# A change to a kernel

A Trainium2 kernel in raw Bass. Each change is traced through the code before it is run; then its result is given, and at the end why.

## The inputs

From the reference program:

~~~python
kernel_name = 'mk_metaformer_d1_conv_nhwc256_r4_10b186'
~~~

The reference program's inputs, by name, type and shape:

~~~text
x: float32 [32, 16, 16, 64]
L0_conv_w_q: float32 [1, 1, 64, 256]
L0_conv_w_k: float32 [1, 1, 64, 256]
L0_conv_w_v: float32 [1, 1, 64, 256]
L0_conv_w_local: float32 [3, 3, 256, 256]
L0_conv_b_local: float32 [256]
L0_conv_w_out: float32 [1, 1, 256, 64]
L0_conv_b_out: float32 [64]
L0_ffn_Wg: float32 [64, 8]
L0_ffn_bg: float32 [8]
L0_ffn_W1: float32 [8, 64, 256]
L0_ffn_b1: float32 [8, 256]
L0_ffn_W2: float32 [8, 256, 64]
L0_ffn_b2: float32 [8, 64]
~~~

## The kernel

This version passes the check below. Parts that the changes do not touch are left out, as marked.

~~~python
import itertools
import numpy as np
import concourse.bass as bass
from concourse import mybir
from contextlib import ExitStack
F32 = mybir.dt.float32
F16 = mybir.dt.float16
U32 = mybir.dt.uint32
ACT = mybir.ActivationFunctionType
ALU = mybir.AluOpType
AX = mybir.AxisListType
B, HI, WI, C = 32, 16, 16, 64
HEADS, DK, WSZ = 8, 32, 8
HC = HEADS * DK
E, HID = 8, 256
P = 128
WT = WSZ * WSZ
NT = B * HI * WI // P
TG = 4
NG = NT // TG
GT = TG * P
IG = GT // (HI * WI)
PAIRS = HEADS // 2
TAPS = 9
PADW = WI + 4
PADH = HI + 2
KH = HID // P
BT = 2 * TG
CLS = E * (E - 1) // 2
CAP = NT * P
DYN = NT - 1
BLOCKS = CLS + DYN
NOROW = NT * P
ROW = 2 * C + 4
# ... lines 35 to 37 left out
REC = R_B2 + C // 2
SLOTS = 22
REACH = 6
LANES = 16
GANG = 4
EPS_C, EPS_T = 1e-6, 1e-5
SCALE = DK ** -0.5
XS = 16.0
WS = 16.0
def at(g, per, extra):
    return g * per + extra
def sh(g, d):
    return g + d
def real(g):
    return 0 <= g < NG
def is_step(g, s):
    return g == s
def tile(g, u):
    return sh(g, u // TG), u % TG
def idx(g, per, extra=0):
    return at(g, per, extra)
def wait(eng, sem, value):
    if value > 0:
        eng.wait_ge(sem, value)
def steps(body, first, last):
    for s in range(first, last + 1):
        body(s)
TP = (TAPS + 1) // 2
QT = NT // 4
LOADS = (0, QT // 2, QT, 2 * QT, 3 * QT, NT)
LAST = NG + 3
BATCH = [(2 * b, 2) for b in range(NG // 2)]
NB = len(BATCH)
LATE = NG // 2 - 3
SHARED = NG // 2 - 2
def stats_slot(b):
    return 4 * (BATCH[b][0] + BATCH[b][1] + 1) + 2
STEADY = dict(norm=(1, 2, 3), halves=(4, 5, 6, 7), low=(6, 8), turned=9, xs=10, gate=11, gate_out=11, logits=11, top=(12, 12),
              index=(13, 13), classes=(13, 14), tanh=15, ranks=15, ranks_out=15, weights=16, place=17,
              send=(18, 19, 20, 21, 22, 23, 24, 25))
PLANS = {b: STEADY for b in range(3)}
PLANS[3] = dict(STEADY, send=(18, 19, 20, 20, 21, 21, 22, 22))
PLANS[4] = dict(STEADY, top=(12, 12), index=(12, 12), classes=(13, 13), tanh=14, ranks=14, ranks_out=14, weights=15, place=15,
                send=(16, 16, 17, 17, 18, 18, 18, 18))
PLANS[5] = dict(norm=(2, 2, 3), halves=(4, 4, 5, 5), low=(5, 6), turned=7, xs=7, gate=8, gate_out=8, logits=9, top=(10, 10),
                index=(10, 10), classes=(10, 10), tanh=12, ranks=12, ranks_out=12, weights=13, place=13, send=(18,) * 8)
PLANS[6] = dict(norm=(1, 4), power=2, halves=(6, 6, 7, 7), low=(7, 8), turned=9, xs=9, gate=10, gate_out=10, logits=10, top=(11, 11),
                index=(11, 11), classes=(11, 11), tanh=11, ranks=11, ranks_out=11, weights=12, place=12, send=(13,) * 8)
PLANS[7] = dict(norm=(0, 1), power=1, halves=(2, 2, 3, 3), low=(3, 3), turned=4, xs=5, gate=5, gate_out=5, logits=5, top=(6, 6),
                index=(6, 6), classes=(6, 6), tanh=7, ranks=7, ranks_out=7, weights=7, place=7, send=(8,) * 8)
def parts(b, step, g, u):
    slots = PLANS[b].get(step, ())
    return [k for k, slot in enumerate(slots if isinstance(slots, tuple) else (slots,)) if stats_slot(b) + slot == 4 * g + u]
def due(step, g, u):
    return [(b, k) for b in range(NB) for k in parts(b, step, g, u)]
EARLY = 5
FIRST = TG * (BATCH[EARLY][0] + BATCH[EARLY][1]) - CLS
REST = DYN - FIRST
HEAD = 7
TABLE = FIRST + 5
def full_of(j):
    if j < FIRST:
        return j
    return j - CLS if j >= FIRST + CLS else None
def block_of(d):
    return d if d < FIRST else d + CLS
PAIR_OF = list(itertools.combinations(range(E), 2))
def groups(b):
    return range(BATCH[b][0], BATCH[b][0] + BATCH[b][1])
def tiles_of(b):
    return range(TG * BATCH[b][0], TG * (BATCH[b][0] + BATCH[b][1]))
def program(nc, x, w_qk, w_vh, w_v, w_local, b_local, w_out, b_out, wg, bg, w1, b2, w2b1, cst, cst16, rows_hbm, out):
    ctx = ExitStack()
    with ctx:
        def sb(name, shape, dt=F32):
            return ctx.enter_context(nc.sbuf_tensor(name, shape, dt))
        def sem(name):
            return ctx.enter_context(nc.semaphore(name))
# ... lines 116 to 166 left out
        tmp = sb("tmp", [P, 2, TG, C])
        g32 = tmp[:].rearrange("p b t c -> p (b t c)")
        vp = sb("vp", [P, 4, BT])
        vs = sb("vs", [P, 4, BT])
        nm = sb("nm", [P, NT])
        half_pow = sb("half_pow", [P, BT])
        xn2 = sb("xn2", [P, 2, TG, C])
        gx = sb("gx", [P, 2, BT, 2, E])
        xs2 = sb("xs2", [P, BT * P], F16)
        lg = sb("lg", [P, BT, E])
        top = sb("top", [P, BT, 8])
        topi = sb("topi", [P, BT, 8], U32)
        pair = sb("pair", [P, 2, BT])
        gs = sb("gs", [P, 3, BT])
        th = sb("th", [P, BT])
        cid = sb("cid", [P, BT])
        oh = sb("oh", [P, BT + 1, CLS], F16)
        rk = sb("rk", [P, BT + 1, CLS])
        pr_ = sb("pr_", [P, BT, CLS])
        cnt = sb("cnt", [P, CLS])
        posu = sb("posu", [P, NT], U32)
        tbl = sb("tbl", [P, 9, CLS])
        took = sb("took", [P, CLS])
        full = sb("full", [P, CLS])
        past = sb("past", [P, CLS], U32)
# ... lines 192 to 203 left out
        x1 = rowb[:, :, C:2 * C]
        def records(flat, first, count):
            return [flat[:, first + k * 2 * REC:first + (k + 1) * 2 * REC].rearrange("p (x r) -> p x r", x=2) for k in range(count)]
        zf = zs[:].rearrange("p b t a c -> p (b t a c)")
# ... lines 208 to 220 left out
        RING = len(wcur)
        SENT_FROM = RING - 10
        banks = [ctx.enter_context(nc.psum_tensor(f"bank{i}", [P, 512], F32)) for i in range(8)]
# ... lines 224 to 287 left out
        stats2_ready = sem("stats2_ready")
        ln2_step = sem("ln2_step")
        ln2_ready = sem("ln2_ready")
        high2_ready = sem("high2_ready")
        half2_ready = sem("half2_ready")
        norm2_ready = sem("norm2_ready")
        xt2_done = sem("xt2_done")
        xs2_ready = sem("xs2_ready")
        gate_done = sem("gate_done")
        lg_ready = sem("lg_ready")
        route_step = sem("route_step")
        gap_ready = sem("gap_ready")
        tanh_ready = sem("tanh_ready")
        weights_ready = sem("weights_ready")
        class_ready = sem("class_ready")
        rank_done = sem("rank_done")
        rank_ready = sem("rank_ready")
        pos_ready = sem("pos_ready")
        sent = [sem("sent_early"), sem("sent_late")]
        rows_set = sem("rows_set")
        filled = sem("filled")
        last_ready = sem("last_ready")
        tb_ready = sem("tb_ready")
        power_in = sem("power_in")
        power_out = sem("power_out")
# ... lines 313 to 334 left out
        def rt_bank(b):
            return turn[XT] if b < LATE else turn[XSWAP]
        def gate_words(b):
            return rt_bank(b)[:, 0:TG * BATCH[b][1] * 2 * E]
        def rank_words(b):
            return turn[X16][:, 2 * P:2 * P + (TG * BATCH[b][1] + 1) * CLS]
# ... lines 341 to 345 left out
        def half(bank):
            return bank[:, 0:256].bitcast(F16)
        def weights_of(j):
            if full_of(j) is None:
                lo, hi = PAIR_OF[j - FIRST]
                return wrec[:, lo:hi + 1:hi - lo]
            return wcur[full_of(j) % RING]
        def values_of(eng, words, most):
            _, values = nc.values_load_multi_w_load_instructions(
                words, engines=[eng.engine], min_val=0, max_val=most,
                skip_runtime_bounds_check_because="the table is written on the chip from counts that lie in this range")
            return values
        @block.sync
        def _(sp):
            def load_x(k):
                tiles = slice(LOADS[k], LOADS[k + 1])
                sp.dma_start(x_sb[:, tiles, :], x_tiles[:, tiles, :]).then_inc(x_in[k], 16)
# ... lines 363 to 367 left out
            for k in range(2):
                sp.dma_start(rows[2:3, k * C:(k + 1) * C], b_out.unsqueeze(0)).then_inc(rows_in, 16)
            for k in range(2):
                sp.dma_start(wloc[:, k], w_local.rearrange("a b i o -> i (a b) o")[k * P:(k + 1) * P]).then_inc(wloc_in, 16)
            for k in range(2, len(LOADS) - 1):
                load_x(k)
            sp.dma_start(bg_sb[:], bg.unsqueeze(0).broadcast_to([P, E])).then_inc(ffn_in, 16)
            for h in range(2):
                sp.dma_start(wg_sb[h * C:(h + 1) * C, :], wg).then_inc(ffn_in, 16)
# ... lines 377 to 382 left out
            sp.wait_ge(rows_set, 4)
            sp.dma_start(rows_hbm.rearrange("(k n) r -> n k r", n=CAP)[0:P], zrow[:].unsqueeze(1).broadcast_to([P, CLS + 1, ROW])).then_inc(filled, 16)
            for j in range(BLOCKS):
                d, k = full_of(j), j - FIRST
# ... lines 387 to 405 left out
        def _(pool):
            nc.gpsimd.memset(ident[:], 0.0).then_inc(pool_step, 1)
            nc.gpsimd.memset(ones32[:], 1.0).then_inc(ident_ready, 1)
            pool.wait_ge(pool_step, 1)
            nc.gpsimd.affine_select(out=ident[:], in_=ident[:], compare_op=ALU.not_equal, fill=1.0, base=0,
                                    pattern=[[-1, P]], channel_multiplier=1).then_inc(ident_ready, 1)
            pool.wait_ge(ident_ready, 2)
            nc.gpsimd.tensor_copy(ident16[:], ident[:]).then_inc(ident_ready, 1)
            for w in range(2):
                pool.wait_ge(ident_ready, 3 + w)
                nc.gpsimd.tensor_copy(sel16[:, w].rearrange("p (k a c) -> p k a c", k=2, c=WSZ),
                                      ident16[:].rearrange("p (a n c) -> p a n c", n=2, c=WSZ)[:, :, w].unsqueeze(1)
                                      .broadcast_to([P, 2, WSZ, WSZ])).then_inc(ident_ready, 1)
            for k in range(2):
                rows_k = slice(k * C, (k + 1) * C)
                pool.wait_ge(ident_ready, 5 + k)
                nc.gpsimd.tensor_copy(both16[rows_k], ident16[rows_k, rows_k].unsqueeze(1).broadcast_to([C, 2, C])).then_inc(ident_ready, 1)
            pool.wait_ge(ident_ready, 7)
            nc.gpsimd.memset(xsp[:], 0.0).then_inc(zeroed, 1)
            nc.gpsimd.memset(half_pow[:], -0.5).then_inc(rows_set, 1)
# ... lines 426 to 428 left out
            def before_normalise(g, u):
                if u == 1:
                    wait(pool, norm_ready, at(g, 1, 0))
                    if is_step(g, 2):
                        pool.wait_ge(rstd_ready, 2)
                    if is_step(g, 4):
                        pool.wait_ge(rstd_ready, 3)
                if u == 2:
                    wait(pool, half_ready, at(g, 2, 1))
                    wait(pool, x16_done, at(g, 1, -1))
                    wait(pool, xswap_done, at(g, 1, -1))
            def normalise(g, u):
                b = g % 2
                def of_tile(a):
                    return a[:, bass.ds(idx(g, TG), TG)].unsqueeze(2).broadcast_to([P, TG, C])
                if u == 1:
                    nc.gpsimd.tensor_tensor(xc[:, b], x_sb[:, bass.ds(idx(g, TG), TG), :], of_tile(mean), ALU.subtract).then_inc(half_ready, 1)
                if u == 2:
                    nc.gpsimd.tensor_tensor(xn[:, b], xc[:, b], of_tile(rstd), ALU.mult).then_inc(xn_ready, 1)
                    nc.gpsimd.tensor_tensor(hl[:, b, :, 0, :], xc[:, b], of_tile(rstd), ALU.mult).then_inc(half_ready, 1)
                if u == 3:
                    wait(pool, xn_ready, at(g, 1, 0))
                    wait(pool, half_ready, at(g, 2, 2))
                    nc.gpsimd.tensor_tensor(hl[:, b, :, 1, :], xn[:, b], hl[:, b, :, 0, :], ALU.subtract).then_inc(norm_ready, 1)
            pool_n = [0]
            def link(ins):
                pool_n[0] += 1
                ins.then_inc(ln2_step, 1)
            def linked():
                pool.wait_ge(ln2_step, pool_n[0])
            def token_norm(b, part):
                n = TG * BATCH[b][1]
# ... lines 461 to 463 left out
                if part == 0:
                    wait(pool, stats2_ready, groups(b)[-1] + 1)
                    if b == 0:
                        pool.wait_ge(rows_set, 4)
                    link(nc.gpsimd.tensor_tensor(a, me, mo, ALU.subtract))
                    link(nc.gpsimd.tensor_tensor(v, qe, qo, ALU.add))
# ... lines 470 to 488 left out
                    link(nc.gpsimd.tensor_tensor(rstd[:, lo:hi], r, a, ALU.mult))
                    linked()
                    nc.gpsimd.tensor_tensor(nm[:, lo:hi], m, rstd[:, lo:hi], ALU.mult).then_inc(ln2_ready, 1)
            def power(b):
                n = TG * BATCH[b][1]
                pool.wait_ge(power_in, b - SHARED + 1)
                nc.gpsimd.tensor_tensor(vs[:, 3, 0:n], vs[:, 2, 0:n], half_pow[:, 0:n], ALU.pow).then_inc(power_out, 1)
            def low_half(g):
                tiles = slice(g * TG, (g + 1) * TG)
                wait(pool, high2_ready, g + 1)
                nc.gpsimd.tensor_tensor(row16[:, tiles, C:2 * C], xn2[:, g % 2], row16[:, tiles, 0:C],
                                        ALU.subtract).then_inc(norm2_ready, 1)
            def send(b, k):
                t = tiles_of(b)[k]
                if k == 0:
                    wait(pool, pos_ready, b + 1)
                    wait(pool, weights_ready, b + 1)
                    wait(pool, norm2_ready, groups(b)[-1] + 1)
                    if b == 0:
                        pool.wait_ge(filled, 16)
                nc.gpsimd.indirect_dma_start(out=rows_hbm, out_offset=bass.IndirectOffsetOnAxis(ap=posu[:, t:t + 1], axis=0),
                                             in_=rowb[:, t], in_offset=None, bounds_check=CLS * CAP - 1,
                                             oob_is_err=False).then_inc(sent[int(b > EARLY)], 16)
            def body(g):
                nn = sh(g, 2)
                for u in range(TG):
                    for b, k in due("norm", g, u):
                        if b < SHARED:
                            token_norm(b, k)
                    for b, k in due("power", g, u):
                        power(b)
                    for b, k in due("low", g, u):
                        if b < LATE:
                            low_half(groups(b)[k])
                    for b, k in due("send", g, u):
                        send(b, k)
                    t, v = tile(g, u)
                    if real(t):
                        if real(nn):
                            before_normalise(nn, u)
                            normalise(nn, u)
                        wait(pool, rs_ready, at(t, TG, v + 1))
                        wait(pool, pt_done, at(t, TG, v - 1))
                        nc.gpsimd.tensor_tensor(pn[:, v % 2, :].rearrange("p (h j) -> p h j", h=HEADS), pe_[:, v % 2],
                                                rs[:, v % 2].unsqueeze(2).broadcast_to([P, HEADS, WT]), ALU.mult).then_inc(pn_ready, 1)
            for u in range(1, TG):
                before_normalise(1, u)
                normalise(1, u)
            steps(body, 0, LAST)
            for j in range(BLOCKS):
                wait(pool, comb_ready, j + 1)
                if full_of(j) is None:
                    k = j - FIRST
                    pool.wait_ge(masked, k + 1)
                    idx_j = oidx[:, k:k + 1]
                else:
# ... lines 545 to 548 left out
            for k in range(LANES):
                pool.wait_ge(stored[k], 16 * len(range(k, BLOCKS, LANES)))
        @block.scalar
        def _(act):
# ... lines 553 to 580 left out
            def second_xs(b):
                n = TG * BATCH[b][1]
                wait(act, xt2_done, b + 1)
                wait(act, gate_done, b)
                nc.scalar.copy(xs2[:, 0:n * P], rt_bank(b)[:].bitcast(F16)[:, 0:n * P]).then_inc(xs2_ready, 1)
            def gate_out(b):
                n = TG * BATCH[b][1]
                wait(act, gate_done, b + 1)
                wait(act, lg_ready, b - 1)
                nc.scalar.copy(gx[:, b % 2, 0:n], gate_words(b).rearrange("p (t k e) -> p t k e", t=n, k=2)).then_inc(gate_out_ready, 1)
            def gate_tanh(b):
                n = TG * BATCH[b][1]
                wait(act, gap_ready, b + 1)
                wait(act, weights_ready, b)
                nc.scalar.activation(th[:, 0:n], gs[:, 2, 0:n], ACT.Tanh, scale=0.5).then_inc(tanh_ready, 1)
            def ranks_out(b):
                n = TG * BATCH[b][1]
                wait(act, rank_done, b + 1)
                wait(act, pos_ready, b)
                nc.scalar.copy(rk[:, 0:n + 1], rank_words(b).rearrange("p (t k) -> p t k", k=CLS)).then_inc(rank_ready, 1)
            def conv_weights_out(u):
                if u == 0:
                    for j in range(2):
                        act.wait_ge(vl_done, j + 1)
                        nc.scalar.copy(vl[:, 2 * j:2 * j + 2], vlb[j][:].rearrange("p (m o) -> p m o", m=2)).then_inc(vl_ready, 1)
                if u == 1:
                    act.wait_ge(vl_done, 3)
                    nc.scalar.copy(vl[0:C, TP - 1], vlb[2][0:C, 0:HC]).then_inc(vl_ready, 1)
                for j in range(2):
                    if u == j + 1:
                        act.wait_ge(vlT_done, j + 1)
                        nc.scalar.copy(vlT[:, 2 * j:2 * j + 2], vltb[j][:].rearrange("p (m a c) -> p m a c", m=2, a=2)).then_inc(vlT_ready, 1)
                if u == 2:
                    act.wait_ge(vlT_done, 3)
                    nc.scalar.copy(vlT[:, TP - 1, :, 0:C], vltb[2][:, 0:2 * C].rearrange("p (a c) -> p a c", a=2)).then_inc(vlT_ready, 1)
                if u == 3:
                    act.wait_ge(cw_done, 1)
                    nc.scalar.mul(cv32[:, 8 * C:], banks[3][0:C, 0:C], WS).then_inc(cw_ready, 1)
                    act.wait_ge(cw_done, 2)
                    nc.scalar.mul(cv32[:, 0:8 * C], banks[4][0:C, :], WS).then_inc(cw_ready, 1)
            def keys_out(nxt, pr):
                wait(act, a_done, at(nxt, PAIRS, pr + 1))
                wait(act, dots_done, at(nxt, TG, -TG))
                dst = aa[:, nxt % 2, pr, :].rearrange("p (n ty c) -> p ty n c", n=2, c=WSZ)
                nc.scalar.mul(dst, turn[a_turn[pr]][:].rearrange("p (ty n c) -> p ty n c", n=2, c=WSZ), 1.0 / WS).then_inc(a_ready, 1)
            def values_out(g, u):
                t, v = tile(g, u - 4)
                if real(t):
                    wait(act, z_done, at(t, TG, v + 1))
                    wait(act, att_done, at(t, 1, -1))
                    nc.scalar.copy(zs[:, t % 2, v], zb[:].rearrange("p (a b) -> p a b", a=PAIRS)).then_inc(z_ready, 1)
# ... lines 632 to 708 left out
            def rows_t(j):
                wait(act, xt3_done, j + 1)
                wait(act, hid_done, 2 * (j - 2))
                nc.scalar.copy(xtt[:, j % 3], half(xtb[j % 2])[:, 0:P]).then_inc(xt3_ready, 1)
# ... lines 713 to 725 left out
        def _(dve):
            n = [0]
            def link(ins):
                n[0] += 1
                ins.then_inc(dve_step, 1)
                dve.wait_ge(dve_step, n[0])
            rn = [0]
            def rstep(ins):
                rn[0] += 1
                ins.then_inc(route_step, 1)
                return rn[0]
            def rlink(ins):
                dve.wait_ge(route_step, rstep(ins))
            def variance(eps, lo, hi):
                me, qe, mo, qo = (st[:, lo:hi, k] for k in (1, 2, 4, 5))
                m, a, b_, v = (t[:, lo:hi] for t in (mean, va, vb, vc))
                link(nc.vector.tensor_tensor(m, me, mo, ALU.add))
                link(nc.vector.tensor_tensor(a, me, mo, ALU.subtract))
                link(nc.vector.tensor_tensor(b_, qe, qo, ALU.add))
                link(nc.vector.tensor_scalar(m, m, 0.5, None, ALU.mult))
                link(nc.vector.tensor_tensor(a, a, a, ALU.mult))
                link(nc.vector.tensor_scalar(b_, b_, 1.0 / C, eps, ALU.mult, ALU.add))
                link(nc.vector.scalar_tensor_tensor(v, a, 0.25, b_, ALU.mult, ALU.add))
                nc.vector.tensor_copy(a, v).then_inc(sq_in, 1)
            def rsqrt(count, lo, hi):
                r, a, b_, v = (t[:, lo:hi] for t in (rstd, va, vb, vc))
                dve.wait_ge(sq_done, count)
                link(nc.vector.reciprocal(r, b_))
                link(nc.vector.tensor_tensor(b_, r, r, ALU.mult))
                link(nc.vector.tensor_tensor(a, b_, v, ALU.mult))
                link(nc.vector.tensor_scalar(a, a, -0.5 * XS, 1.5 * XS, ALU.mult, ALU.add))
                nc.vector.tensor_tensor(r, r, a, ALU.mult).then_inc(rstd_ready, 1)
                dve.wait_ge(rstd_ready, count)
            def statistics(lo, hi):
                dve.wait_ge(x_in[max(k for k in range(len(x_in)) if LOADS[k] <= lo)], 16)
                for v in range(lo, hi):
                    nc.vector.bn_stats(st[:, v, :], x_sb[:, v, :]).then_inc(stats1_ready, 1)
# ... lines 763 to 766 left out
            def normalise(g, src, hb):
                b = g % 2
                for v in range(TG):
                    ins = nc.vector.tensor_scalar(xn[:, b, v], src[:, idx(g, TG, v), :], mean[:, bass.ds(idx(g, TG, v), 1)],
                                                  rstd[:, bass.ds(idx(g, TG, v), 1)], ALU.subtract, ALU.mult)
                ins.then_inc(half_ready, 1)
                wait(dve, half_ready, at(g, 2, hb + 1))
                nc.vector.tensor_copy(hl[:, b, :, 0, :], xn[:, b]).then_inc(half_ready, 1)
                wait(dve, half_ready, at(g, 2, hb + 2))
                nc.vector.tensor_tensor(hl[:, b, :, 1, :], xn[:, b], hl[:, b, :, 0, :],
                                        ALU.subtract).then_inc(norm_ready, 1)
            def gate_logits(b):
                n = TG * BATCH[b][1]
                gl = gx[:, b % 2, 0:n]
                wait(dve, gate_out_ready, b + 1)
                rlink(nc.vector.scalar_tensor_tensor(lg[:, 0:n], gl[:, :, 0], 1.0 / (XS * WS),
                                                     bg_sb[:].unsqueeze(1).broadcast_to([P, n, E]), ALU.mult, ALU.add))
                nc.vector.scalar_tensor_tensor(lg[:, 0:n], gl[:, :, 1], 1.0 / (XS * WS), lg[:, 0:n], ALU.mult, ALU.add).then_inc(lg_ready, 1)
            def top_two(b, k):
                wait(dve, lg_ready, b + 1)
                for v in range(k * TG, (k + 1) * TG):
                    ins = nc.vector.max(top[:, v], lg[:, v])
                rstep(ins)
            def top_index(b, k):
                dve.wait_ge(route_step, rn[0])
                for v in range(k * TG, (k + 1) * TG):
                    ins = nc.vector.max_index(topi[:, v], top[:, v], lg[:, v])
                rstep(ins)
            def classes(b, part):
                n = TG * BATCH[b][1]
                low, high = (pair[:, k, 0:n] for k in range(2))
                fall, tied, signed = (gs[:, k, 0:n] for k in range(3))
                c2 = cid[:, 0:n]
                if part == 0:
                    dve.wait_ge(route_step, rn[0])
                    both = topi[:, 0:n, 0:2]
                    rstep(nc.vector.tensor_reduce(low, both, axis=AX.X, op=ALU.min))
                    rstep(nc.vector.tensor_reduce(high, both, axis=AX.X, op=ALU.max))
                    rstep(nc.vector.tensor_tensor(tied, topi[:, 0:n, 0], topi[:, 0:n, 1], ALU.is_gt))
                    rstep(nc.vector.tensor_tensor(fall, top[:, 0:n, 1], top[:, 0:n, 0], ALU.subtract))
                if part == 1:
                    dve.wait_ge(route_step, rn[0])
                    rstep(nc.vector.tensor_tensor(tied, tied, fall, ALU.mult))
                    rlink(nc.vector.scalar_tensor_tensor(c2, low, float(E), high, ALU.mult, ALU.add))
                    wait(dve, tanh_ready, b)
                    nc.vector.scalar_tensor_tensor(signed, tied, 2.0, fall, ALU.mult, ALU.subtract).then_inc(gap_ready, 1)
                    if b == 0:
                        dve.wait_ge(cst_in, 32)
                    wait(dve, rank_done, b)
                    if b > 0 and BATCH[b][1] < BATCH[b - 1][1]:
                        rlink(nc.vector.memset(oh[:, n], 0.0))
                    nc.vector.tensor_tensor(oh[:, 0:n], c2.unsqueeze(2).broadcast_to([P, n, CLS]),
                                            cst_sb[:, 0].unsqueeze(1).broadcast_to([P, n, CLS]), ALU.is_equal).then_inc(class_ready, 1)
            def weights(b):
                n = TG * BATCH[b][1]
                tiles = slice(tiles_of(b)[0], tiles_of(b)[-1] + 1)
                wait(dve, tanh_ready, b + 1)
                rstep(nc.vector.tensor_scalar(rowb[:, tiles, 2 * C], th[:, 0:n], 0.5, 0.5, ALU.mult, ALU.add))
                nc.vector.tensor_scalar(rowb[:, tiles, 2 * C + 1], th[:, 0:n], -0.5, 0.5, ALU.mult, ALU.add).then_inc(weights_ready, 1)
            def positions(b):
                n = TG * BATCH[b][1]
                tiles = slice(tiles_of(b)[0], tiles_of(b)[-1] + 1)
                wait(dve, rank_ready, b + 1)
                if b == 0:
                    rstep(nc.vector.tensor_copy(cnt[:], cst_sb[:, 1]))
                dve.wait_ge(route_step, rn[0])
                rlink(nc.vector.tensor_tensor(pr_[:, 0:n], rk[:, 0:n], cnt[:].unsqueeze(1).broadcast_to([P, n, CLS]), ALU.add))
                rstep(nc.vector.tensor_tensor(cnt[:], cnt[:], rk[:, n], ALU.add))
                rlink(nc.vector.tensor_tensor(pr_[:, 0:n], pr_[:, 0:n], oh[:, 0:n], ALU.mult))
                with nc.allow_low_precision(reason="one term of each sum is not zero, and it is a whole number below 2 ** 24"):
                    nc.vector.tensor_reduce(posu[:, tiles], pr_[:, 0:n], axis=AX.X, op=ALU.add).then_inc(pos_ready, 1)
            def token_norm(b, part):
                n = TG * BATCH[b][1]
                lo, hi = tiles_of(b)[0], tiles_of(b)[-1] + 1
                me, qe, mo, qo = (st[:, lo:hi, k] for k in (1, 2, 4, 5))
                m, a, v, r = (vs[:, k, 0:n] for k in range(4))
                if part == 0:
                    wait(dve, stats2_ready, groups(b)[-1] + 1)
                    rstep(nc.vector.tensor_tensor(a, me, mo, ALU.subtract))
                    rstep(nc.vector.tensor_tensor(v, qe, qo, ALU.add))
# ... lines 847 to 860 left out
            def plain_halves(b, k):
                wait(dve, ln2_ready, b + 1)
                for t in tiles_of(b)[2 * k:2 * k + 2]:
                    g = t // TG
                    if t % TG == 0:
                        wait(dve, norm2_ready, g - 1)
                    rstep(nc.vector.tensor_scalar(xn2[:, g % 2, t % TG], x1[:, t], rstd[:, t:t + 1], nm[:, t:t + 1], ALU.mult, ALU.add))
            def low_half(g):
                tiles = slice(g * TG, (g + 1) * TG)
                dve.wait_ge(route_step, rn[0])
                wait(dve, norm2_ready, g)
                wait(dve, high2_ready, g + 1)
                nc.vector.tensor_tensor(row16[:, tiles, C:2 * C], xn2[:, g % 2], row16[:, tiles, 0:C],
                                        ALU.subtract).then_inc(norm2_ready, 1)
            base, k0 = cst_sb[:, 1], cst_sb[:, 5]
            jcol = cst_sb[:, 4, 0:1]
            def last_blocks():
                dve.wait_ge(route_step, rn[0])
                nc.vector.scalar_tensor_tensor(lastu[:], cnt[0:1], float(-P), base[0:1], ALU.add, ALU.max).then_inc(last_ready, 1)
            def full_blocks(part):
                count_full(part)
                scan_full(full[:])
                pick_class()
                place_blocks()
                split_full(part)
            def count_full(part):
                rstep(nc.vector.tensor_copy(tbl[:, 0:2], cst_sb[:, 2:4]))
                rlink(nc.vector.tensor_tensor(tbl[:, 3], cnt[:], base, ALU.subtract))
                rlink(nc.vector.tensor_scalar(tblu[:, 0], tbl[:, 3], float(P - 1), float(P), ALU.add, ALU.max))
                rlink(nc.vector.tensor_scalar(tblu[:, 1], tblu[:, 0], 7, None, ALU.logical_shift_right))
                rlink(nc.vector.tensor_scalar(full[:], tblu[:, 1], 1.0, None, ALU.subtract))
                if part == 0:
                    rstep(nc.vector.memset(tbl[:, 2], 0.0))
                else:
                    rstep(nc.vector.tensor_copy(tbl[:, 2], took[:]))
                    rlink(nc.vector.tensor_tensor(tbl[:, 8], full[:], took[:], ALU.subtract))
            def scan_full(f):
                rlink(nc.vector.tensor_tensor_scan(tbl[:, 4], ones32[:], f, 0.0, ALU.mult, ALU.add))
                rlink(nc.vector.tensor_scalar(tbl[:, 5], tbl[:, 4], jcol, None, ALU.is_le))
                rstep(nc.vector.reduce_sum(tcol[:, 0:1], tbl[:, 5], axis=AX.X))
                rlink(nc.vector.tensor_tensor(tbl[:, 6], tbl[:, 5], f, ALU.mult))
                rstep(nc.vector.reduce_sum(tcol[:, 1:2], tbl[:, 6], axis=AX.X))
            def pick_class():
                rlink(nc.vector.tensor_scalar(tbl[:, 7], k0, tcol[:, 0:1], None, ALU.is_equal))
                rlink(nc.vector.tensor_tensor(tbl[:, 5:8], tbl[:, 0:3], tbl[:, 7:8].broadcast_to([P, 3, CLS]), ALU.mult))
                rstep(nc.vector.reduce_sum(tb[:, 0:3], tbl[:, 5:8], axis=AX.X))
            def place_blocks():
                rlink(nc.vector.tensor_tensor(tcol[:, 2:3], jcol, tcol[:, 1:2], ALU.subtract))
                rstep(nc.vector.tensor_tensor(tcol[:, 2:3], tcol[:, 2:3], tb[:, 2:3], ALU.add))
                rlink(nc.vector.tensor_scalar(tcol[:, 3:4], tcol[:, 0:1], float(CLS), float(P), ALU.is_lt, ALU.mult))
                rlink(nc.vector.tensor_tensor(tcol[:, 3:4], tcol[:, 3:4], tcol[:, 2:3], ALU.mult))
                rlink(nc.vector.scalar_tensor_tensor(tb[:, 2:3], tcol[:, 0:1], float(CAP), tcol[:, 3:4], ALU.mult, ALU.add))
                nc.vector.memset(tb[:, 3:4], 0.0).then_inc(tb_ready, 1)
            def split_full(part):
                if part == 0:
                    rlink(nc.vector.tensor_tensor(took[:], full[:], tbl[:, 4], ALU.subtract))
                    rlink(nc.vector.tensor_scalar(took[:], took[:], float(FIRST), 0.0, ALU.add, ALU.max))
                    rlink(nc.vector.tensor_tensor(took[:], took[:], full[:], ALU.min))
                else:
                    rstep(nc.vector.tensor_scalar(tbl[:, 4], full[:], float(P), float(P), ALU.mult, ALU.add))
                    rlink(nc.vector.tensor_scalar(tbl[:, 5], full[:], 0.0, None, ALU.is_gt))
                    rlink(nc.vector.tensor_tensor(tbl[:, 4], tbl[:, 4], tbl[:, 3], ALU.subtract))
                    rlink(nc.vector.tensor_tensor(tbl[:, 4], tbl[:, 4], tbl[:, 5], ALU.mult))
                    rlink(nc.vector.tensor_scalar(past[:], tbl[:, 4], jcol, float(NOROW), ALU.is_gt, ALU.mult))
            def read_table(part):
                if part == 0:
                    dve.wait_ge(tb_done, 1)
                bank, first, n = (banks[5], 0, FIRST) if part == 0 else (outb[1], 2 * P, REST)
                nc.vector.tensor_copy(tbu[:, part * FIRST:part * FIRST + n], bank[0:3, first:first + n]).then_inc(table_ready, 1)
                dve.wait_ge(table_ready, part + 1)
            experts = [None, None]
# ... lines 932 to 946 left out
            def body(g):
# ... lines 948 to 952 left out
                if is_step(g, 3):
                    dve.wait_ge(ffn_in, 16 * 4)
                    link(nc.vector.tensor_scalar(wg_sb[:], wg_sb[:], WS, None, ALU.mult))
                    link(nc.vector.tensor_copy(wg_hl[:, 0], wg_sb[:]))
                    nc.vector.tensor_tensor(wg_hl[:, 1], wg_sb[:], wg_hl[:, 0], ALU.subtract).then_inc(gatew_ready, 1)
                    nc.vector.memset(oh[:, BT], 0.0).then_inc(gatew_ready, 1)
                for u in range(TG):
                    t, v = tile(g, u)
                    if real(t):
                        src = dots[v % 2][:].rearrange("p (h j) -> p h j", h=HEADS)
                        wait(dve, dots_done, at(t, TG, v + 1))
                        nc.vector.tensor_reduce(mx[:, v % 2], src, axis=AX.X, op=ALU.max).then_inc(mx_ready, 1)
                        wait(dve, mx_ready, at(t, TG, v + 1))
                        wait(dve, exp_ready, at(t, TG, v - 1))
                        nc.vector.tensor_tensor(sc[:, v % 2], src, mx[:, v % 2].unsqueeze(2).broadcast_to([P, HEADS, WT]),
                                                ALU.subtract).then_inc(sub_ready, 1)
                    t, v = tile(g, u - 1)
                    if real(t):
                        wait(dve, exp_ready, at(t, TG, v + 1))
                        nc.vector.reduce_sum(sm[:, v % 2], pe_[:, v % 2], axis=AX.X).then_inc(sum_ready, 1)
                        wait(dve, sum_ready, at(t, TG, v + 1))
                        wait(dve, pn_ready, at(t, TG, v - 1))
# ... lines 975 to 1003 left out
                    if is_step(g, 0) and u == 3:
# ... lines 1005 to 1007 left out
                        dve.wait_ge(cv_ready, 1)
                        nc.vector.tensor_tensor(cv[0:C, :, 1, :], cvt, cv[0:C, :, 0, :], ALU.subtract).then_inc(cv_ready, 1)
                    if is_step(g, 3):
                        dve.wait_ge(w1_high, u + 1)
                        nc.vector.scalar_tensor_tensor(rec16[:, 2 * u:2 * u + 2, HID:2 * HID], w1s[:, 2 * u:2 * u + 2], WS,
                                                       rec16[:, 2 * u:2 * u + 2, 0:HID], ALU.mult, ALU.subtract).then_inc(w1_ready, 1)
                        if u == 3:
                            dve.wait_ge(w1_high, 5)
                            low = rec16[32:C, :, 2 * R_B2:2 * REC]
                            nc.vector.tensor_tensor(low, b2s[32:C], low, ALU.subtract).then_inc(w1_ready, 1)
                    if is_step(g, -1) and u == 0:
                        statistics(QT // 2, QT)
# ... lines 1020 to 1063 left out
                    if u == 3 and nn == 0:
                        normalise(nn, x_sb, 0)
                        dve.wait_ge(g_halves, 2)
                        nc.vector.tensor_tensor(g_lo[:], g32, g_hi[:], ALU.subtract).then_inc(g_ready, 1)
                    if is_step(g, 0) and u == 0:
                        rsqrt(2, QT // 2, QT)
            steps(body, -2, LAST)
            last_blocks()
            def combine(j):
                row = xr[:, j % SLOTS]
                wait(dve, ffn2_done, j + 1)
                wait(dve, stored[j % LANES], 16 * (j // LANES))
                nc.vector.scalar_tensor_tensor(ob[:, j % LANES], outb[j % 2][:, 0:C], row[:, 2 * C:2 * C + 1], row[:, C:2 * C],
                                               ALU.mult, ALU.add).then_inc(comb_step, 1)
                dve.wait_ge(comb_step, j + 1)
                nc.vector.scalar_tensor_tensor(ob[:, j % LANES], outb[j % 2][:, C:2 * C], row[:, 2 * C + 1:2 * C + 2], ob[:, j % LANES],
                                               ALU.mult, ALU.add).then_inc(comb_ready, 1)
            def mask(k):
                j = FIRST + k
                dve.wait_ge(row_in[j % SLOTS], 16 * (j // SLOTS + 1))
                nc.vector.scalar_tensor_tensor(oidx[:, k:k + 1], xr[:, j % SLOTS, 2 * C + 2:2 * C + 3].bitcast(U32), 2 * NOROW - 1,
                                               past[:, k:k + 1], ALU.bitwise_and, ALU.bitwise_or).then_inc(masked, 1)
# ... lines 1086 to 1111 left out
        def _(pe):
            def early_hold(n):
                for _ in range(n):
                    nc.tensor.matmul(banks[2][:, 0:P], ident[:], ident[:], start=True, stop=True)
# ... lines 1116 to 1132 left out
            def conv_weights(u):
# ... lines 1134 to 1146 left out
                for j in range(3):
                    if (j == 0 and u == 1) or (j > 0 and u == 2):
                        pe.wait_ge(vl_ready, min(j + 2, 3))
                        if j == 2:
                            pe.wait_ge(vlT_ready, 1)
# ... lines 1152 to 1167 left out
            def do_a(nxt, pr):
                bank = turn[a_turn[pr]]
                rhs = xsp[:, nxt % 3, :, 1:1 + HI, 2:2 + WI]
                for hv, wsp in enumerate((g_hi, g_lo)):
                    last = nc.tensor.matmul(bank[:], wsp[:, pr * P:(pr + 1) * P], rhs, start=(hv == 0), stop=(hv == 1))
                last.then_inc(a_done, 1)
            def window_read(g):
                for b in range(LATE):
                    if 4 * g - 1 <= stats_slot(b) + PLANS[b]["turned"] <= 4 * g + 2:
                        wait(pe, xs2_ready, b + 1)
                    if 4 * g - 1 <= stats_slot(b) + PLANS[b]["gate"] <= 4 * g + 2:
                        wait(pe, gate_out_ready, b + 1)
            def hold(n):
                for _ in range(n):
                    nc.tensor.matmul(banks[1][:], ident16[:], rec16[:, 0:2, 0:HID], start=True, stop=True)
            def second_xt(b, g):
                wait(pe, norm2_ready, groups(b)[-1] + 1)
                if b < LATE:
                    if real(sh(g, -2)):
                        wait(pe, x1_ready, at(sh(g, -2), 2, 2))
                else:
                    wait(pe, xw_ready, NG)
                    wait(pe, gate_out_ready, b)
                for v, t in enumerate(tiles_of(b)):
                    last = nc.tensor.transpose(rt_bank(b)[:].bitcast(F16)[:, v * P:(v + 1) * P], row16[:, t, 0:2 * C], ident16[:])
                last.then_inc(xt2_done, 1)
            def gate_logits(b, g, u):
                n = TG * BATCH[b][1]
                wait(pe, xs2_ready, b + 1)
                if b < LATE and real(sh(g, -2)):
                    wait(pe, x1_ready, at(sh(g, -2), 2, 2 if u == 3 else 0))
                if b == 0:
                    pe.wait_ge(gatew_ready, 2)
                for v in range(n):
                    last = nc.tensor.matmul(gate_words(b)[:, v * 2 * E:(v + 1) * 2 * E], xs2[:, v * P:(v + 1) * P],
                                            wg_hl[:].rearrange("p k e -> p (k e)"), start=True, stop=True)
                last.then_inc(gate_done, 1)
            def ranks(b, g):
                n = TG * BATCH[b][1]
                wait(pe, class_ready, b + 1)
                wait(pe, rank_ready, b)
                wait(pe, a_ready, min(at(sh(g, 1), PAIRS, 0), PAIRS * NG))
                if b == 0:
                    pe.wait_ge(cst_in, 32)
# ... lines 1212 to 1244 left out
            def taps(prv, lo, hi):
                if lo == 0:
                    wait(pe, y_ready, at(prv, 1, 0))
                    if is_step(prv, 0):
                        pe.wait_ge(cv_in, 16)
                for k in range(lo, hi):
                    rhs = xsp[:, prv % 3, :, k // 3:k // 3 + HI, 1 + k % 3:1 + k % 3 + WI]
                    last = nc.tensor.matmul(attb[:], cv[:, k].rearrange("p a c -> p (a c)"), rhs,
                                            start=(k == 0), stop=False, skip_group_check=True)
                if hi == TAPS:
                    last.then_inc(conv_done, 1)
            def attended(prv):
                wait(pe, z_ready, at(prv, TG, TG))
                for k in range(2):
                    for hf in range(2):
                        pr = 2 * hf + k
                        last = nc.tensor.matmul(attb[hf * C:(hf + 1) * C, :], wvo[:, pr], zs[:, prv % 2, :, pr, :],
                                                start=False, stop=(k == 1), skip_group_check=True)
                last.then_inc(att_done, 1)
            def transposed(g, u):
                t, v = tile(g, u - 3)
                if real(t):
                    wait(pe, pn_ready, at(t, TG, v + 1))
                    wait(pe, pt_ready, at(t, TG, v))
                    if is_step(t, 0) and v == 0:
                        pe.wait_ge(ybias_ready, 1)
                    for pr in range(PAIRS):
                        last = nc.tensor.transpose(ptb[:, pr * P:(pr + 1) * P], pn[:, v % 2, pr * P:(pr + 1) * P], ident[:])
                    last.then_inc(pt_done, 1)
# ... lines 1274 to 1373 left out
            def rows_t(j):
                wait(pe, row_in[j % SLOTS], 16 * (j // SLOTS + 1))
                wait(pe, xt3_ready, j - 1)
                nc.tensor.transpose(half(xtb[j % 2])[:, 0:P], xr[:, j % SLOTS, 0:C].bitcast(F16), ident16[:]).then_inc(xt3_done, 1)
# ... lines 1378 to 1415 left out
_INS = ['L0_conv_w_local', 'L0_conv_b_local', 'L0_conv_w_out',
        'L0_conv_b_out', 'L0_ffn_Wg', 'L0_ffn_bg', 'L0_ffn_W1']
def kernel(**inputs):
# ... lines 1419 to 1425 left out
    laid.update((name, np.ascontiguousarray(inputs[name])) for name in _INS)
# ... lines 1427 to 1441 left out
    for name, a in laid.items():
        a = np.ascontiguousarray(a)
        arrays[f"in_{name}"] = a
        args.append(nc.dram_tensor(f"in_{name}", a.shape, mybir.dt.from_np(a.dtype), kind="ExternalInput").ap())
    args.append(nc.dram_tensor("rows_hbm", ((CLS + 1) * CAP, ROW), F32, kind="Internal").ap())
    args.append(nc.dram_tensor("out", (B * HI * WI, C), F32, kind="ExternalOutput").ap())
# ... lines 1448 to 1451 left out
~~~

## The check

Each version is built for the chip and then run in the instruction-level simulator with its race detector on. The run must end, and the outputs must be finite and agree with the reference within bounds. A version can fail by a data race, a semaphore race, a deadlock, NaN or inf, wrong values, a read of memory that it has not written, or a refusal by the build. The simulator fills memory that was never written with NaN and refuses most reads of bytes that still belong to an earlier tile.

## Change 1, to the kernel above

~~~diff
--- before.py
+++ after.py
@@ -69,11 +69,12 @@
 BATCH = [(2 * b, 2) for b in range(NG // 2)]
 NB = len(BATCH)
 LATE = NG // 2 - 3
+ASIDE = 4
 SHARED = NG // 2 - 2
 def stats_slot(b):
     return 4 * (BATCH[b][0] + BATCH[b][1] + 1) + 2
 STEADY = dict(norm=(1, 2, 3), halves=(4, 5, 6, 7), low=(6, 8), turned=9, xs=10, gate=11, gate_out=11, logits=11, top=(12, 12),
-              index=(13, 13), classes=(13, 14), tanh=15, ranks=15, ranks_out=15, weights=16, place=17,
+              index=(13, 13), classes=(13, 14), gaps=14, tanh=16, ranks=15, ranks_out=15, weights=17, place=17, counts=18,
               send=(18, 19, 20, 21, 22, 23, 24, 25))
 PLANS = {b: STEADY for b in range(3)}
 PLANS[3] = dict(STEADY, send=(18, 19, 20, 20, 21, 21, 22, 22))
@@ -176,7 +177,7 @@
         lg = sb("lg", [P, BT, E])
         top = sb("top", [P, BT, 8])
         topi = sb("topi", [P, BT, 8], U32)
-        pair = sb("pair", [P, 2, BT])
+        pair = sb("pair", [P, 3, BT])
         gs = sb("gs", [P, 3, BT])
         th = sb("th", [P, BT])
         cid = sb("cid", [P, BT])
@@ -297,6 +298,9 @@
         lg_ready = sem("lg_ready")
         route_step = sem("route_step")
         gap_ready = sem("gap_ready")
+        pairs_ready = sem("pairs_ready")
+        counts_used = sem("counts_used")
+        counts_ready = sem("counts_ready")
         tanh_ready = sem("tanh_ready")
         weights_ready = sem("weights_ready")
         class_ready = sem("class_ready")
@@ -498,6 +502,24 @@
                 wait(pool, high2_ready, g + 1)
                 nc.gpsimd.tensor_tensor(row16[:, tiles, C:2 * C], xn2[:, g % 2], row16[:, tiles, 0:C],
                                         ALU.subtract).then_inc(norm2_ready, 1)
+            def gaps(b):
+                n = TG * BATCH[b][1]
+                fall, tied, signed = (gs[:, k, 0:n] for k in range(3))
+                wait(pool, pairs_ready, b + 1)
+                wait(pool, tanh_ready, b)
+                link(nc.gpsimd.tensor_tensor(fall, top[:, 0:n, 1], top[:, 0:n, 0], ALU.subtract))
+                link(nc.gpsimd.tensor_tensor(tied, pair[:, 2, 0:n], pair[:, 0, 0:n], ALU.is_gt))
+                linked()
+                link(nc.gpsimd.tensor_tensor(tied, tied, fall, ALU.mult))
+                linked()
+                link(nc.gpsimd.tensor_tensor(fall, tied, fall, ALU.subtract))
+                linked()
+                nc.gpsimd.tensor_tensor(signed, tied, fall, ALU.add).then_inc(gap_ready, 1)
+            def counts(b):
+                n = TG * BATCH[b][1]
+                wait(pool, counts_used, b + 1)
+                wait(pool, counts_ready, b)
+                nc.gpsimd.tensor_tensor(cnt[:], cnt[:], rk[:, n], ALU.add).then_inc(counts_ready, 1)
             def send(b, k):
                 t = tiles_of(b)[k]
                 if k == 0:
@@ -520,6 +542,10 @@
                     for b, k in due("low", g, u):
                         if b < LATE:
                             low_half(groups(b)[k])
+                    for b, k in due("gaps", g, u):
+                        gaps(b)
+                    for b, k in due("counts", g, u):
+                        counts(b)
                     for b, k in due("send", g, u):
                         send(b, k)
                     t, v = tile(g, u)
@@ -597,6 +623,7 @@
                 n = TG * BATCH[b][1]
                 wait(act, rank_done, b + 1)
                 wait(act, pos_ready, b)
+                wait(act, counts_ready, min(b, ASIDE))
                 nc.scalar.copy(rk[:, 0:n + 1], rank_words(b).rearrange("p (t k) -> p t k", k=CLS)).then_inc(rank_ready, 1)
             def conv_weights_out(u):
                 if u == 0:
@@ -784,6 +811,7 @@
                 nc.vector.scalar_tensor_tensor(lg[:, 0:n], gl[:, :, 1], 1.0 / (XS * WS), lg[:, 0:n], ALU.mult, ALU.add).then_inc(lg_ready, 1)
             def top_two(b, k):
                 wait(dve, lg_ready, b + 1)
+                wait(dve, gap_ready, min(b, ASIDE))
                 for v in range(k * TG, (k + 1) * TG):
                     ins = nc.vector.max(top[:, v], lg[:, v])
                 rstep(ins)
@@ -794,22 +822,28 @@
                 rstep(ins)
             def classes(b, part):
                 n = TG * BATCH[b][1]
-                low, high = (pair[:, k, 0:n] for k in range(2))
+                low, high, first = (pair[:, k, 0:n] for k in range(3))
                 fall, tied, signed = (gs[:, k, 0:n] for k in range(3))
                 c2 = cid[:, 0:n]
                 if part == 0:
                     dve.wait_ge(route_step, rn[0])
                     both = topi[:, 0:n, 0:2]
                     rstep(nc.vector.tensor_reduce(low, both, axis=AX.X, op=ALU.min))
-                    rstep(nc.vector.tensor_reduce(high, both, axis=AX.X, op=ALU.max))
-                    rstep(nc.vector.tensor_tensor(tied, topi[:, 0:n, 0], topi[:, 0:n, 1], ALU.is_gt))
-                    rstep(nc.vector.tensor_tensor(fall, top[:, 0:n, 1], top[:, 0:n, 0], ALU.subtract))
+                    if b < ASIDE:
+                        rstep(nc.vector.tensor_reduce(first, topi[:, 0:n, 0:1], axis=AX.X, op=ALU.max))
+                    else:
+                        rstep(nc.vector.tensor_tensor(tied, topi[:, 0:n, 0], topi[:, 0:n, 1], ALU.is_gt))
+                        rstep(nc.vector.tensor_tensor(fall, top[:, 0:n, 1], top[:, 0:n, 0], ALU.subtract))
+                    nc.vector.tensor_reduce(high, both, axis=AX.X, op=ALU.max).then_inc(pairs_ready, 1)
                 if part == 1:
                     dve.wait_ge(route_step, rn[0])
-                    rstep(nc.vector.tensor_tensor(tied, tied, fall, ALU.mult))
+                    wait(dve, pairs_ready, b + 1)
+                    if b >= ASIDE:
+                        rstep(nc.vector.tensor_tensor(tied, tied, fall, ALU.mult))
                     rlink(nc.vector.scalar_tensor_tensor(c2, low, float(E), high, ALU.mult, ALU.add))
-                    wait(dve, tanh_ready, b)
-                    nc.vector.scalar_tensor_tensor(signed, tied, 2.0, fall, ALU.mult, ALU.subtract).then_inc(gap_ready, 1)
+                    if b >= ASIDE:
+                        wait(dve, tanh_ready, b)
+                        nc.vector.scalar_tensor_tensor(signed, tied, 2.0, fall, ALU.mult, ALU.subtract).then_inc(gap_ready, 1)
                     if b == 0:
                         dve.wait_ge(cst_in, 32)
                     wait(dve, rank_done, b)
@@ -830,8 +864,14 @@
                 if b == 0:
                     rstep(nc.vector.tensor_copy(cnt[:], cst_sb[:, 1]))
                 dve.wait_ge(route_step, rn[0])
-                rlink(nc.vector.tensor_tensor(pr_[:, 0:n], rk[:, 0:n], cnt[:].unsqueeze(1).broadcast_to([P, n, CLS]), ALU.add))
-                rstep(nc.vector.tensor_tensor(cnt[:], cnt[:], rk[:, n], ALU.add))
+                wait(dve, counts_ready, min(b, ASIDE))
+                added = nc.vector.tensor_tensor(pr_[:, 0:n], rk[:, 0:n], cnt[:].unsqueeze(1).broadcast_to([P, n, CLS]), ALU.add)
+                if b < ASIDE:
+                    added.then_inc(counts_used, 1)
+                    wait(dve, counts_used, b + 1)
+                else:
+                    rlink(added)
+                    rstep(nc.vector.tensor_tensor(cnt[:], cnt[:], rk[:, n], ALU.add))
                 rlink(nc.vector.tensor_tensor(pr_[:, 0:n], pr_[:, 0:n], oh[:, 0:n], ALU.mult))
                 with nc.allow_low_precision(reason="one term of each sum is not zero, and it is a whole number below 2 ** 24"):
                     nc.vector.tensor_reduce(posu[:, tiles], pr_[:, 0:n], axis=AX.X, op=ALU.add).then_inc(pos_ready, 1)
~~~

### Trace

1. The diff, hunk by hunk.
- Constants: adds `ASIDE = 4`. `STEADY` gains `gaps=14` and `counts=18`, and moves `tanh` 15→16 and `weights` 16→17.
- Buffers: `pair` grows from [P,2,8] to [P,3,8], 32 bytes more per partition.
- Semaphores: adds `pairs_ready`, `counts_used`, `counts_ready`.
- Pool: adds `gaps(b)` (reads `top`, `pair`; writes `gs`; increments `gap_ready`) and `counts(b)` (reads `rk`; writes `cnt`; increments `counts_ready`).
- Pool `body`: two new loops over `due`.
- Scalar `ranks_out`: waits on `counts_ready`.
- Vector `top_two`: waits on `gap_ready`.
- Vector `classes`: splits its work at `b < ASIDE`, and `high` now increments `pairs_ready`.
- Vector `positions`: `added` increments `counts_used` for `b < ASIDE`; otherwise the old path runs.

2. Constants. NT = 32·16·16/128 = 64, NG = 16, and there are 8 batches of two groups, so n = 8 = BT for every batch. LATE = 5, SHARED = 6, LAST = 19. `stats_slot(b)` = 4·(2b+3)+2, giving 14, 22, 30, 38, 46, 54, 62, 70. Growth of 32 bytes needs no sum.

3. Does the arithmetic of `gaps` match the old one for b = 0? `first` is a max over the single element `topi[:,0:n,0:1]`, so it copies the first index as fp32. `low` is the min of both indices. `first > low` is then the same as topi0 > topi1. With T the masked product, the old result is 2T − fall. The new chain forms T, then T − fall, then T + (T − fall). The results match. Each dependent step is preceded by `linked()`, which waits for the full `pool_n`. The first two operations write different planes of `gs`.

4. Are the operands written and ordered for b = 0..3? `first` is written before `high` on the Vector queue, which the Trainium skill calls strict FIFO, and `high` carries `pairs_ready`. Pool waits `pairs_ready` ≥ b+1. The next overwrite of `top` waits `gap_ready` ≥ min(b,4), so batch 1 waits for 1 and batch 3 for 3. The overwrite of `gs` plane 2 waits `tanh_ready` ≥ b. All of these operands are in SBUF, so GpSimd's lack of PSUM access is not touched.

5. Can `cnt` and `rk` be touched too early for b = 0..3? Vector's `added` reads both and increments `counts_used`; Pool's `counts` waits `counts_used` ≥ b+1 before writing `cnt`. The next `positions` waits `counts_ready` ≥ b, and `ranks_out` waits the same before rewriting `rk`. At b = 4 both wait for 4, which batches 0..3 supply. Vector's own update of `cnt` for b ≥ 4 therefore follows Pool's last legitimate one. Closed by `wait(dve, counts_ready, min(b, ASIDE))`.

6. Slot order for b = 0. Vector `classes` runs in slots 27 and 28, Pool `gaps` in slot 28, tanh in slot 30, `positions` in slot 31 and `counts` in slot 32. Every wait looks to the same or an earlier slot, so no cycle arises here.

7. Which batches carry the new steps in their plans? `PLANS[0..2]` are `STEADY`. `PLANS[3] = dict(STEADY, send=...)` inherits `gaps=14, counts=18`. `PLANS[4] = dict(STEADY, top=(12, 12), ...)` is also built from `STEADY`. It overrides `tanh`, `weights`, `place` and others, but neither `gaps` nor `counts`, so batch 4 inherits both. `PLANS[5..7]` are built without `STEADY`, so `.get` returns `()` for them.

8. Does any guard stop b = 4 on Pool? The new loops are `for b, k in due("gaps", g, u): gaps(b)` and `for b, k in due("counts", g, u): counts(b)`. Neither tests `b < ASIDE`, unlike `low` beside them with `if b < LATE`. `due` ranges over all NB batches. For batch 4, gaps falls on slot 46+14 = 60 (g = 15, u = 0) and counts on 46+18 = 64 (g = 16, u = 0). Both lie within `steps(body, 0, LAST)`, as LAST is 19.

9. What does `gaps(4)` do? Vector also computes batch 4's `signed` and increments `gap_ready`, because 4 ≥ ASIDE. Pool's `wait(pool, pairs_ready, 5)` is met since `high` increments for every batch. Pool then rewrites `gs` using plane 2 of `pair`, left from batch 3, and adds a surplus `gap_ready` increment. The read of `gs[:, 2]` by `gate_tanh(4)` needs only `gap_ready` ≥ 5, which Vector's increment supplies. No printed wait orders Pool's late write against that read, so a race there is possible. Scalar's loop order is left out, so a transitive order cannot be ruled out.

10. What does `counts(4)` do? It executes `wait(pool, counts_used, b + 1)`, which is `counts_used` ≥ 5. The only increment is `added.then_inc(counts_used, 1)` under `if b < ASIDE`, so batches 0, 1, 2 and 3 bring it to 4. Batch 4 takes the `else` path with `rlink(added)`. The fifth increment never comes, and Pool stops for ever at slot 64.

11. What follows behind the stop? The sends of batch 4 (slots 62 to 64) include two at slot 62, two at 63 and four at 64. In slot 64 `counts` comes before `send`, so four rows of batch 4 and all sends of batches 5..7 are never issued. `power(7)` at slot 71 and the final scatter loop are behind it as well. The run cannot end.

12. Weighing. The stop in step 10 is certain on every schedule, from printed lines alone. The possible race on `gs` and the surplus `gap_ready` increment in step 9 come from the same inherited plan and occur earlier on Pool, so a race report could come first. That order depends partly on unprinted Scalar lines. The forecast is a hang at `counts(4)`, with a data race as the second candidate.

Verdict before the run: it deadlocks (chance of passing: 3 in 100).

### Result

The version was refused by the build.

~~~text
AssertionError: tensor_tensor on nc.gpsimd: is_gt with in0 dt.float32, in1 dt.float32 and out dt.float32 has no Pool-engine datapath: with a floating-point out the Pool engine runs only pow, or add, subtract and mult on floating-point inputs (neuron-cc: NCC_IBIR766 "the Pool engine only supports pow/add/subtract/mult for float TensorTensor", or NCC_IXCG966 / NCC_IXCG083 when in0 is a 32- or 64-bit integer); use nc.vector.tensor_tensor
  line 563, in _: steps(body, 0, LAST)
  line 64, in steps: body(s)
  line 546, in body: gaps(b)
  line 511, in gaps: link(nc.gpsimd.tensor_tensor(tied, pair[:, 2, 0:n], pair[:, 0, 0:n], ALU.is_gt))
~~~

## Trying a fix

The message refuses `is_gt` in `tensor_tensor` on `nc.gpsimd` with fp32 inputs and output: with a floating-point output, Pool's `tensor_tensor` runs only pow, or add, subtract and mult on floating-point inputs. Change 1 moved that comparison into `gaps`; the build meets it at line 511 through `gaps(b)`, line 546. The flag can come from Vector. For `b < ASIDE`, Vector already spends one instruction copying the first index into plane 2 of `pair`; making that instruction the comparison adds none, and `pairs_ready` already covers the plane. Pool keeps the arithmetic. Behind the refusal stands step 10's stop: `PLANS[4]` inherits `gaps` and `counts`, while only batches 0 to 3 increment `counts_used`, so `counts(4)` waits for a fifth increment. Both Pool loops need `b < ASIDE`, which also removes `gaps(4)`'s surplus writes.

~~~diff
--- before.py
+++ after.py
@@ -509,7 +509,6 @@
                 wait(pool, tanh_ready, b)
                 link(nc.gpsimd.tensor_tensor(fall, top[:, 0:n, 1], top[:, 0:n, 0], ALU.subtract))
-                link(nc.gpsimd.tensor_tensor(tied, pair[:, 2, 0:n], pair[:, 0, 0:n], ALU.is_gt))
                 linked()
-                link(nc.gpsimd.tensor_tensor(tied, tied, fall, ALU.mult))
+                link(nc.gpsimd.tensor_tensor(tied, pair[:, 2, 0:n], fall, ALU.mult))
                 linked()
                 link(nc.gpsimd.tensor_tensor(fall, tied, fall, ALU.subtract))
@@ -544,7 +543,9 @@
                             low_half(groups(b)[k])
                     for b, k in due("gaps", g, u):
-                        gaps(b)
+                        if b < ASIDE:
+                            gaps(b)
                     for b, k in due("counts", g, u):
-                        counts(b)
+                        if b < ASIDE:
+                            counts(b)
                     for b, k in due("send", g, u):
                         send(b, k)
@@ -831,5 +832,5 @@
                     rstep(nc.vector.tensor_reduce(low, both, axis=AX.X, op=ALU.min))
                     if b < ASIDE:
-                        rstep(nc.vector.tensor_reduce(first, topi[:, 0:n, 0:1], axis=AX.X, op=ALU.max))
+                        rstep(nc.vector.tensor_tensor(first, topi[:, 0:n, 0], topi[:, 0:n, 1], ALU.is_gt))
                     else:
                         rstep(nc.vector.tensor_tensor(tied, topi[:, 0:n, 0], topi[:, 0:n, 1], ALU.is_gt))
~~~

Pool keeps only subtract, mult and add in `gaps`, and Vector's comparison has the form the passing kernel used. Batch 4 takes Vector's path alone, so four `counts_used` increments meet four Pool waits. The next batch's `top_two` waits for `gap_ready` before plane 2 of `pair` is rewritten. No buffer or semaphore is added. The remaining risk is an order that rests on left-out Scalar or Vector lines; a pass is likely. Chance of passing: 85 in 100.

The patched version passed the check.

The run confirms the three hunks together: the refusal is gone and no hang shows; it was not run on a chip, and neither guard was tested alone. The patch cures the fault. It gives up moving the comparison to Pool. "Both Pool loops need `b < ASIDE`" is too strong: setting `gaps=()` and `counts=()` in `PLANS[4]` would skip the same calls, since `parts` would then find no slot.

## Why change 1 failed

The rule that decides the case comes from the build's message: a Pool `tensor_tensor` must have an operation that the engine runs for its dtypes. `pair` and `gs` take the default `dt=F32` of `sb`, so the comparison had no integer form there. Before the change the comparison stood on `nc.vector`. Emission stopped at batch 0, slot 28 (g = 7, u = 0), before any wait could execute.

On a chip. The build refuses this version, so no program exists and nothing reaches a chip.

The trace in hindsight. Step 12's forecast was wrong: it weighed a hang and a data race and left out a refusal by the build. Step 4 left the gap. It tested the operands of `gaps` only for ordering and for memory ("All of these operands are in SBUF, so GpSimd's lack of PSUM access is not touched") and did not ask whether `ALU.is_gt` is an operation Pool can run on float32. Step 3 checked the algebra of the comparison and likewise took the engine for granted. A hint was printed: the Pool `tensor_tensor` calls shown in the passing kernel use only `subtract`, `add`, `mult` and `pow`, while `is_gt` is on `nc.vector`. The hint alone does not state the rule.

Steps 7, 8, 10 and 11 describe a second fault that stands in the code. The build stopped earlier, so that hang was not run. Step 11's "four rows of batch 4" is a miscount: each `send` scatters one tile with one row per partition, so the four sends at slot 64 carry four tiles of 128 rows. The patched version does not have it, because both loops gain `if b < ASIDE:`; the same guard removes step 9's possible race.

To carry over. When an elementwise operation moves from Vector to Pool, check the ALU operation together with its input and output dtypes against what Pool supports, besides ordering and PSUM access: a float32 `is_gt` in `tensor_tensor` is refused there, while add, subtract, mult and pow are accepted.
